# A change to a kernel

A Trainium2 kernel in Tile. Each change is traced through the code before it is run; then its result is given, and at the end why.

## The inputs

From the reference program:

~~~python
kernel_name = 'mk_gnn_preln_d4_gnn_r8_9b9afd'
~~~

The reference program's inputs, by name, type and shape:

~~~text
x: float32 [1250, 512]
src: int32 [20000]
dst: int32 [20000]
L0_gnn_W_l: float32 [512, 512]
L0_gnn_b_l: float32 [512]
L0_gnn_W_r: float32 [512, 512]
L0_gnn_gamma: float32 [512]
L0_gnn_beta: float32 [512]
L1_gnn_norm1_g: float32 [512]
L1_gnn_norm1_b: float32 [512]
L1_gnn_norm2_g: float32 [512]
L1_gnn_norm2_b: float32 [512]
L1_gnn_W_conv: float32 [512, 512]
L1_gnn_b_conv: float32 [512]
L1_gnn_Wq: float32 [512, 512]
L1_gnn_Wk: float32 [512, 512]
L1_gnn_Wv: float32 [512, 512]
L1_gnn_Wo: float32 [512, 512]
L1_gnn_proj: float32 [256, 64]
L2_gnn_Ws: float32 [8, 512, 64]
L2_gnn_Wb: float32 [8, 64]
L2_gnn_a_w: float32 [8, 128]
L2_gnn_a_b: float32 [8]
L3_gnn_W: float32 [512, 1536]
~~~

## The kernel

This version passes the check below. Parts that the changes do not touch are left out, as marked.

~~~python
from contextlib import ExitStack
import concourse.bass as bass
import concourse.tile as tile
from concourse import mybir
from concourse.masks import make_identity
from concourse._compat import with_exitstack
F32 = mybir.dt.float32
F32R = mybir.dt.float32r
F16 = mybir.dt.float16
BF16 = mybir.dt.bfloat16
I32 = mybir.dt.int32
AF = mybir.ActivationFunctionType
ALU = mybir.AluOpType
AX = mybir.AxisListType
PSUM = bass.MemoryType.PSUM
DRAM = bass.MemoryType.DRAM
N, D, E = 1250, 512, 20000
KD = D // 128
H, DH = 8, 64
VECS = ("b_l", "gamma", "beta", "n1g", "n1b", "n2g", "n2b", "b_conv")
NT = 10
TAIL = N - 9 * 128
NP = NT * 128
WN, NW = 10, 125
CAP, STEP = 256, 32
ROWS = (E - CAP) // STEP + 1
# ... lines 27 to 31 left out
STEEP = float(2.0 ** 100)
TINY = 1e-30
GS = 256.0
class Fast:
    def __init__(self, ctx, tc, a, dbg=None):
        self.ctx, self.tc, self.nc, self.a, self.dbg = ctx, tc, tc.nc, a, dbg
        nc = self.nc
        self.right = ctx.enter_context(ExitStack())
        self.wpool = self.right.enter_context(tc.tile_pool(name="wts", bufs=1, side="right"))
        self.cpool = self.right.enter_context(ExitStack())
        cp = self.cpool.enter_context(tc.tile_pool(name="cnt", bufs=1, side="right"))
        self.C = cp.tile([128, NT, N], F16, name="fC")
        dram = ctx.enter_context(tc.tile_pool(name="dram", bufs=1, space=DRAM))
        self.Ld = dram.tile([128, NT, N], F32, name="fLd")
        self.xd = dram.tile([128, NT, D], F32, name="fxd")
        self.degd = dram.tile([2, NW, WN], F32, name="fdegd")
        self.tabs = [dram.tile([ROWS, CAP], I32, name=f"tab_{n}") for n in ("dst", "src")]
        self.const = const = ctx.enter_context(tc.tile_pool(name="const", bufs=1))
        self.stat = ctx.enter_context(tc.tile_pool(name="stat", bufs=2))
        self.x = x = const.tile([128, NT, D], F32, name="fx")
# ... lines 52 to 66 stand in the diff
        self.first = first
        self.eps = const.tile([128, 1], F32, name="feps")
        nc.vector.memset(self.eps, EPS)
        self.ones = const.tile([128, 128], F32, name="fones")
        nc.vector.memset(self.ones, 1.0)
        self.tiny = const.tile([128, 1], F32, name="ftiny")
        nc.vector.memset(self.tiny, 2.0 ** -60)
        self.flags = const.tile([128, 8], F32, name="flags")
        nc.vector.memset(self.flags, 0.0)
        self.low = const.tile([128, 1], F32, name="low")
        nc.gpsimd.iota(self.low, pattern=[[0, 1]], base=0, channel_multiplier=WN,
                       allow_small_or_imprecise_dtypes=True)
        self.ident = const.tile([128, 128], F32, name="fident")
        make_identity(nc, self.ident)
    def dump(self, name, ap):
        if self.dbg and name in self.dbg:
            self.nc.sync.dma_start(self.dbg[name], ap)
    def load_x(self, b0, b1):
        rows = self.a["x"][: 9 * 128, :].rearrange("(b p) d -> p b d", p=128)
        self.nc.sync.dma_start(self.x[:, b0:b1, :], rows[:, b0:b1, :])
    def bank(self, ps, name):
        return ps.tile([128, 512], F32, tag="mm", name=name)
    def windows(self, pool, ps):
        nc = self.nc
        ff = pool.tile([1, ROWS], F32, name="first_f")
        nc.vector.tensor_copy(ff, self.first)
        one = pool.tile([128, 512], F32, name="one_row")
        nc.vector.memset(one, 1.0)
        lt = pool.tile([128, 512], F32, name="lt")
        cnt = pool.tile([128, 2], F32, name="cnt")
        for i, (c0, c1) in enumerate(((0, 512), (512, ROWS))):
            pf = self.bank(ps, f"pf_{i}")
            nc.tensor.matmul(pf[:NW, : c1 - c0], lhsT=self.ones[:1, :NW], rhs=ff[:, c0:c1], start=True, stop=True)
            nc.vector.scalar_tensor_tensor(lt[:NW, : c1 - c0], pf[:NW, : c1 - c0], self.low[:NW],
                                           one[:NW, : c1 - c0], op0=ALU.is_lt, op1=ALU.mult,
                                           accum_out=cnt[:NW, i : i + 1])
        nc.vector.tensor_scalar(cnt[:NW, 0:1], cnt[:NW, 0:1], cnt[:NW, 1:2], -1.0, op0=ALU.add, op1=ALU.add)
        nc.vector.tensor_scalar(cnt[:NW, 0:1], cnt[:NW, 0:1], 0.0, None, op0=ALU.max)
        idx = pool.tile([128, 1], I32, name="idx")
        nc.vector.tensor_copy(idx[:NW], cnt[:NW, 0:1])
        self.got = []
        for i, nm in enumerate(("dst", "src")):
            g = pool.tile([128, CAP], I32, name=f"got_{nm}")
            nc.gpsimd.indirect_dma_start(out=g[:NW], out_offset=None, in_=self.tabs[i],
                                         in_offset=bass.IndirectOffsetOnAxis(ap=idx[:NW, :1], axis=0))
            self.got.append(g)
    def codes(self, pool, keep, ps):
        nc = self.nc
# ... lines 115 to 122 stand in the diff
        valid = pool.tile([128, 1], F32, name="valid")
        nc.vector.memset(valid, 0.0)
        nc.vector.scalar_tensor_tensor(ok[:NW], rel[:NW], float(WN), ok[:NW], op0=ALU.is_lt, op1=ALU.mult,
                                       accum_out=valid[:NW])
        nc.vector.tensor_scalar(hi[:NW], src[:NW], 7, None, op0=ALU.arith_shift_right)
# ... lines 128 to 133 stand in the diff
                                           accum_out=deg[:NW, r : r + 1])
        rd = pool.tile([128, 2, WN], F32, name="rd")
        nc.vector.tensor_scalar(rd[:NW, 0, :], deg[:NW], 1.0, GS, op0=ALU.max, op1=ALU.mult)
# ... lines 137 to 157 stand in the diff
        nc.gpsimd.iota(ids, pattern=[[1, 128], [0, 4]], base=0, channel_multiplier=0,
                       allow_small_or_imprecise_dtypes=True)
        flat = codes.rearrange("p c w j -> p c (w j)")
        NG = (NW + 1) * 2 // 4
        for g0 in range(0, NG, 5):
            ng = min(5, NG - g0)
            oh = []
            for i, w in ((0, NT * WN), (1, 128)):
                t = pool.tile([128, 5, w, 4], F16, tag=f"oh{i}", name=f"oh{i}_{g0}", bufs=2)
# ... lines 167 to 169 left out
                oh.append(t)
            for w0 in range(g0 * 2, min(g0 * 2 + 10, NW), 5):
                pc = self.bank(ps, f"pc_{w0}")[:, : NT * 5 * WN].rearrange("p (a w r) -> p a w r", a=NT, w=5)
                for w in range(w0, w0 + 5):
                    for j in range(2):
                        c = 2 * w + j - 4 * g0
                        nc.tensor.matmul(pc[:, :, w - w0, :], lhsT=oh[1][:, c // 4, :, c % 4],
                                         rhs=oh[0][:, c // 4, :, c % 4].rearrange("p (a b) -> p a b", b=WN),
                                         start=(j == 0), stop=(j == 1))
                nc.scalar.copy(self.C[:, :, w0 * WN : (w0 + 5) * WN].rearrange("p a (w r) -> p a w r", r=WN), pc)
                yield
    def log_counts(self, s, pool):
        nc = self.nc
        t = pool.tile([128, N], F32, tag="lc", name=f"lc_{s}", bufs=3)
        nc.scalar.activation(t, self.C[:, s, :], AF.Ln, bias=self.tiny)
        nc.vector.scalar_tensor_tensor(t, t, 2.0 ** 90, t, op0=ALU.mult, op1=ALU.min)
        nc.sync.dma_start(self.Ld[:, s, :], t)
    def degrees(self, pool):
        t = pool.tile([128, 2, N], F32, name="frdeg")
# ... lines 189 to 199 stand in the diff
                nc.vector.tensor_scalar(raw[:, k, :], raw[:, k, :], scale[:, k : k + 1], None, op0=ALU.mult)
        hi = self.wpool.tile([128, KD, D], F32R, tag=slots[0], name=f"{name}_hi")
# ... lines 202 to 208 stand in the diff
        for g0, g1 in groups:
            n = g1 - g0
            mv = self.stat.tile([128, n, 2], F32, tag="mv", name=f"mv_{tag}{g0}")
            for b in range(g0, g1):
                st = self.stat.tile([128, 6], F32, tag="bnst", name=f"bnst_{tag}{b}", bufs=4)
                nc.vector.bn_stats(st, x[:, b, :])
                nc.vector.bn_aggr(mv[:, b - g0, :], st)
            rs = self.stat.tile([128, n], F32, tag="lnrs", name=f"lnrs_{tag}{g0}")
# ... lines 217 to 220 left out
            for b in range(g0, g1):
                h = pool.tile([128, D], F32, tag="hb", name=f"h_{tag}{b}", bufs=2)
                nc.scalar.activation(h, x[:, b, :], AF.Relu, scale=rs[:, b - g0 : b - g0 + 1],
                                     bias=nb[:, b - g0 : b - g0 + 1])
                yield b, h
    def transposed(self, h, b, hT, ps, tag):
        nc = self.nc
        pt = self.bank(ps, f"pt_{tag}{b}").rearrange("p (k n) -> p k n", k=KD)
        for k in range(KD):
            nc.tensor.transpose(pt[:, k, :], h[:, k * 128 : (k + 1) * 128], self.ident)
        c = slice(b * 128, (b + 1) * 128)
        nc.scalar.copy(hT[0][:, :, c], pt)
        nc.vector.tensor_sub(hT[1][:, :, c], pt, hT[0][:, :, c].bitcast(F32))
    def project(self, hT, b, w, ps, name):
        pp = self.bank(ps, name)
        c = slice(b * 128, (b + 1) * 128)
        n = 0
        for k in range(KD):
            for i, j in ((0, 0), (0, 1), (1, 0)):
                self.nc.tensor.matmul(pp, lhsT=hT[i][:, k, c], rhs=w[j][:, k, :], start=(n == 0),
                                      stop=(n == 3 * KD - 1))
                n += 1
        return pp
    def projectT(self, hT, w, f, ps, name, m=128):
        for c0, c1 in COLS:
            pp = self.bank(ps, f"{name}_{c0}")[:m, : c1 - c0]
# ... lines 247 to 253 left out
    def split16(self, pg, g, b, flag, name):
        nc = self.nc
        nc.scalar.mul(g[0][:, b, :], pg, GS)
        nc.vector.scalar_tensor_tensor(g[1][:, b, :], pg, GS, g[0][:, b, :], op0=ALU.mult, op1=ALU.subtract)
        junk = self.stat.tile([128, D], BF16, tag="junk", name=f"junk_{name}{b}")
        nc.scalar.activation(junk, pg, AF.Square, accum_out=flag[:, b : b + 1])
    def in_range(self, sq, i, scale):
        nc = self.nc
        m = self.stat.tile([128, 1], F32, tag="mxsq", name=f"mxsq_{i}")
        nc.vector.tensor_reduce(m, sq, AX.X, ALU.add)
        nc.vector.tensor_scalar(m, m, (65000.0 / scale) ** 2, None, op0=ALU.is_le)
        nc.vector.tensor_scalar(self.flags[:, i : i + 1], m, -1.0, 1.0, op0=ALU.mult, op1=ALU.add)
    def aggregate(self, g, f, ps, name):
        for c0, c1 in COLS:
            pa = self.bank(ps, f"{name}_{c0}")[:, : c1 - c0]
# ... lines 269 to 275 left out
    def stats(self, y, c, st):
        self.nc.vector.bn_stats(st[:, c, :], y[:, COLS[c][0] : COLS[c][1]])
    def new_stats(self, name):
        return self.stat.tile([128, 3, 6], F32, tag="bst", name=f"bst_{name}", bufs=6)
    def norm(self, st, name, gamma, beta, sc=None, sh=None):
        nc = self.nc
        mv = self.stat.tile([128, 2], F32, tag="bmv", name=f"bmv_{name}")
        nc.vector.bn_aggr(mv, st)
        if sc is None:
            sc = self.stat.tile([128, 1], F32, tag="bsc", name=f"bsc_{name}", bufs=8)
            sh = self.stat.tile([128, 1], F32, tag="bsh", name=f"bsh_{name}", bufs=8)
        nc.scalar.activation(sc, mv[:, 1:2], AF.Sqrt, bias=self.eps)
        nc.vector.reciprocal(sc, sc)
        nc.vector.tensor_mul(sc, sc, gamma)
        nc.vector.scalar_tensor_tensor(sh, mv[:, 0:1], sc, beta, op0=ALU.mult, op1=ALU.subtract)
        nc.vector.tensor_scalar(sh, sh, -1.0, None, op0=ALU.mult)
        return sc, sh
    def add_transposed(self, y, f, ps, name, func, sc, sh):
        nc = self.nc
        for c, (c0, c1) in enumerate(COLS):
            nc.scalar.activation(y[:, c0:c1], y[:, c0:c1], func, scale=sc, bias=sh)
            b0, b1 = 4 * c, min(4 * c + 4, NT)
            pz = self.bank(ps, f"{name}_{c}").rearrange("p (b n) -> p b n", b=4)
            for b in range(b0, b1):
                nc.tensor.transpose(pz[:, b - b0, :], y[:, b * 128 : (b + 1) * 128], self.ident)
            xf = self.x[:, b0:b1, f * 128 : (f + 1) * 128]
            nc.vector.tensor_add(xf, xf, pz[:, : b1 - b0, :])
    def layers01(self):
        tc, nc, a = self.tc, self.nc, self.a
        col = self.cols
        with ExitStack() as left, ExitStack() as right:
            def pool(stack, name, side="left", **kw):
                return stack.enter_context(tc.tile_pool(name=name, side=side, **kw))
            ps = pool(left, "ps01", bufs=8, space=PSUM)
            lp = pool(left, "l01", bufs=1)
            g = [lp.tile([128, NT, D], F16, name=f"g{i}") for i in range(2)]
            y = lp.tile([128, KD, NP], F32, name="yT")
            nc.gpsimd.memset(y[:, :, N:], 0.0)
            sq = lp.tile([128, 2, NT], F32, name="sq01")
            hp = pool(right, "hTp", side="right", bufs=1)
            hT = [hp.tile([128, KD, NP], F32R, name=f"hT{i}") for i in range(2)]
            def rows0(b):
                pg = self.project(hT, b, wl, ps, f"pg0_{b}")
                self.split16(pg, g, b, sq[:, 0, :], "g0")
            with tc.tile_pool(name="hbp", bufs=1) as hbp:
                with tc.tile_pool(name="cw", bufs=1) as cw:
                    self.windows(cw, ps)
                    wl = None
                    for b, h in self.layernorm_relu("l0", hbp):
                        self.transposed(h, b, hT, ps, "l0")
                        nc.gpsimd.tensor_add(self.x[:, b, :], self.x[:, b, :], h)
                        if b == 1:
                            wl = self.split_w(self.wl_raw, "wl", "CD")
                        if b >= 2:
                            rows0(b - 2)
                        if b == 5:
# ... lines 332 to 338 stand in the diff
                        rows0(b)
                    for f in range(KD):
                        for c0, c1, pp in self.projectT(hT, wr, f, ps, f"pr_{f}"):
# ... lines 342 to 347 stand in the diff
            rdeg, has = self.degrees(up)
            with tc.tile_pool(name="tmp0", bufs=2) as tp:
                def finish0(f, st):
                    sc, sh = self.norm(st, f"l0{f}", col["gamma"][:, f : f + 1], col["beta"][:, f : f + 1])
                    self.add_transposed(y[:, f, :], f, ps, f"pz0_{f}", AF.Relu, sc, sh)
                logs = iter(range(NT))
                todo = None
                for f in range(KD):
                    st = self.new_stats(f"l0{f}")
                    for got in self.aggregate(g, f, ps, f"pa0_{f}"):
                        if got is None:
                            continue
                        c0, c1, pa = got
                        t = tp.tile([128, 512], F32, tag="t", name=f"t0_{f}_{c0}")[:, : c1 - c0]
                        nc.vector.tensor_mul(t, pa, rdeg[:, c0:c1])
                        nc.vector.tensor_add(y[:, f, c0:c1], y[:, f, c0:c1], t)
                        self.stats(y[:, f, :], c0 // 512, st)
                        if c0 == 0 and todo is not None:
                            finish0(*todo)
                        if f < KD - 1:
                            for s in [next(logs, None)]:
# ... lines 369 to 376 stand in the diff
            wc_raw = self.load_w(a["W_conv"], "wconv", "B")
            wk, wq, wv = (self.load_w(a[n], n, t) for n, t in (("Wk", "C"), ("Wq", "D"), ("Wv", "E")))
            ap = pool(left, "att", bufs=1)
            att = Attention(self, ap, y)
            sts = [self.new_stats(f"l1a{k}") for k in range(KD)]
            with tc.tile_pool(name="hbp1", bufs=1) as hbp:
                for b, h in self.layernorm_relu("l1", hbp):
                    self.transposed(h, b, hT, ps, "l1")
                    c = slice(b * 128, (b + 1) * 128)
                    nc.gpsimd.tensor_add(y[:, :, c], hT[0][:, :, c].bitcast(F32), hT[1][:, :, c].bitcast(F32))
                    if b in (5, 9):
                        for k in range(KD):
                            self.stats(y[:, k, :], b // 5 - 1 if b == 5 else 1, sts[k])
                    if b >= 3:
                        att.project(ps, wq, wk, wv, b - 3)
                nc.sync.dma_start(self.xd, self.x)
            sc, sh = up.tile([128, KD], F32, name="sc1"), up.tile([128, KD], F32, name="sh1")
            for k in range(KD):
                self.stats(y[:, k, :], 2, sts[k])
                self.norm(sts[k], f"l1a{k}", col["n1g"][:, k : k + 1], col["n1b"][:, k : k + 1],
                          sc[:, k : k + 1], sh[:, k : k + 1])
            for i in range(7, 10):
                att.project(ps, wq, wk, wv, i)
            pcw = self.bank(ps, "pcw")
            for f in range(KD):
                for k in range(KD):
                    nc.tensor.matmul(pcw[:, f : f + 1], lhsT=wc_raw[:, k, f * 128 : (f + 1) * 128],
                                     rhs=sh[:, k : k + 1], start=(k == 0), stop=(k == KD - 1))
            cw = up.tile([128, KD], F32, name="cw")
            nc.vector.tensor_copy(cw, pcw[:, :KD])
            wc = self.split_w(wc_raw, "wconv", "AC", scale=sc)
            wo = self.load_w(a["Wo"], "Wo", "D")
            side = att.rest(ps, self, wo)
            for b in range(NT):
                pg = self.project(hT, b, wc, ps, f"pg1_{b}")
                self.split16(pg, g, b, sq[:, 1, :], "g1")
                for _ in range(3):
                    next(side, None)
            right.close()
            with tc.tile_pool(name="tmp1", bufs=2, side="right") as tp:
                def norm1(f):
                    at, st = att.outT[:, f, :], self.new_stats(f"l1b{f}")
                    nc.vector.tensor_add(y[:, f, :256], y[:, f, :256], at)
# ... lines 420 to 428 stand in the diff
                        for _ in range(2 if f == 0 else 1):
                            if not done and next(side, "end") == "end":
                                done = True
                                nc.sync.dma_start(self.x, self.xd)
                        if got is None:
                            continue
                        c0, c1, pa = got
                        n = c1 - c0
                        t = tp.tile([128, 512], F32, tag="t", name=f"t1_{f}_{c0}")[:, :n]
                        u = tp.tile([128, 512], F32, tag="u", name=f"u1_{f}_{c0}")[:, :n]
                        nc.vector.tensor_scalar(u, has[:, c0:c1], cw[:, f : f + 1], col["b_conv"][:, f : f + 1],
                                                op0=ALU.mult, op1=ALU.add)
                        nc.vector.tensor_mul(t, pa, rdeg[:, c0:c1])
# ... lines 442 to 453 stand in the diff
        tc, nc, a = self.tc, self.nc, self.a
        with ExitStack() as left:
            def pool(name, stack=left, **kw):
                return stack.enter_context(tc.tile_pool(name=name, **kw))
            gp = pool("gat", bufs=1)
            wx = gp.tile([128, NT, H, DH + 1], F32, name="wx")
            nc.gpsimd.memset(wx[:, :, :, DH:], 1.0)
            prow = [gp.tile([128, N], F32, name=f"prow{i}") for i in range(2)]
            pq = gp.tile([128, NT, 2, H], F32, name="pq")
            e1, e2, rho, bq = (gp.tile([128, NT, H], F32, name=n) for n in ("e1", "e2", "rho", "bq"))
            sel = gp.tile([H, H, 128], F32R, name="sel")
            nc.vector.tensor_copy(sel, self.ident[:H, :H, None].to_broadcast([H, H, 128]))
            rows = [gp.tile([64, N], F32R, name=f"prows{i}") for i in range(2)]
            def sources(hd, b0=0, b1=NT):
                if b0 == 0:
                    us[hd] = ([up.tile([128, NT, 2, DH + 1], F16, tag=f"u{i}", name=f"u{i}_{hd}") for i in range(2)],
                              [up.tile([128, NT, DH + 1], F16, tag=f"n{i}", name=f"n{i}_{hd}") for i in range(2)])
# ... lines 471 to 473 left out
                for i, e in enumerate((e1, e2)):
                    nc.gpsimd.tensor_mul(t[:, b, i, :], wx[:, b, hd, :],
                                         e[:, b, hd : hd + 1].to_broadcast([128, b1 - b0, DH + 1]))
                nc.scalar.copy(f[0][:, b], t[:, b])
# ... lines 478 to 480 left out
            def destination(hd, c, pool, tag):
# ... lines 482 to 486 left out
                nc.scalar.copy(prow[hd % 2][:, c0:c1], pb[:, : c1 - c0])
            us = {}
            up = pool("gu", bufs=2)
            with ExitStack() as inner:
# ... lines 491 to 493 left out
                ws_raw = self.load_w(a["WsR"], "ws", "A")
                other = self.wpool.tile([128, KD, D], F32, tag="E", name="rows_g")
                arow = [other[:, i, :] for i in range(2)]
                wb = t0.tile([128, D], F32, name="wbrow")
                for t, v in zip(arow + [wb], (a["a_l"], a["a_r"], a["Wb"])):
                    nc.sync.dma_start(t, bass.AP(tensor=v.tensor, offset=v.offset, ap=[[0, 128], [1, D]]))
# ... lines 500 to 503 left out
                nc.vector.tensor_reduce(bias, small[:, :DH], AX.X, ALU.add)
# ... lines 505 to 507 left out
                for k in range(KD):
                    for i in range(2):
                        d = other[:, 2 + i, :]
                        nc.gpsimd.tensor_mul(d, ws_raw[:, k, :], arow[i])
                        nc.vector.tensor_reduce(wa[:, k, 32 * i : 32 * i + H],
                                                d.rearrange("p (h e) -> p h e", h=H), AX.X, ALU.add)
# ... lines 514 to 517 left out
                ws = self.split_w(ws_raw, "ws", "CB")
                hT = [t0.tile([128, KD, NP], F32R, name=f"hT2{i}") for i in range(2)]
                sq = t0.tile([128, NT], F32, name="sq2")
                def rows2(b):
                    pw = self.project(hT, b, ws, ps, f"pwx_{b}")
                    nc.vector.tensor_add(wx[:, b, :, :DH], pw.rearrange("p (h e) -> p h e", h=H),
                                         wb.rearrange("p (h e) -> p h e", h=H))
                    junk = self.stat.tile([128, D], BF16, tag="junk", name=f"junk_wx{b}")
                    nc.scalar.activation(junk.rearrange("p (h e) -> p h e", h=H), wx[:, b, :, :DH], AF.Square,
# ... lines 527 to 545 left out
                for b0 in (0, 8):
                    nb = min(8, NT - b0)
                    pt = self.bank(ps, f"pqt{b0}").rearrange("p (b r) -> p b r", b=8)
# ... lines 549 to 576 left out
            tp = pool("g1", bufs=2)
# ... lines 578 to 653 left out
    def layer3(self, out):
        tc, nc, a = self.tc, self.nc, self.a
        with ExitStack() as left:
            def pool(name, stack=left, **kw):
                return stack.enter_context(tc.tile_pool(name=name, **kw))
# ... lines 659 to 668 left out
            with ExitStack() as inner:
                hp = pool("hTp3", inner, bufs=1, side="right")
# ... lines 671 to 673 left out
                def rows3(b):
                    pv = self.project(hT, b, self.w3v, ps, f"pv3_{b}")
# ... lines 676 to 683 left out
                for f in range(KD):
                    for c0, c1, pp in self.projectT(hT, self.w3q, f, ps, f"pq3_{f}"):
                        for i in range(2):
                            r, o = slice(i * 64, i * 64 + 64), slice((1 - i) * 64, (1 - i) * 64 + 64)
                            hi = qs[r, 2 * f + i, c0:c1]
# ... lines 689 to 693 left out
                for f in range(KD):
                    for c0, c1, pp in self.projectT(hT, w, f, ps, f"pk3_{f}"):
                        for i in range(2):
                            r = slice(i * 64, i * 64 + 64)
                            hi = khh[r, 2 * f + i, c0:c1]
# ... lines 699 to 706 left out
            tp = pool("l3t", bufs=2)
# ... lines 708 to 711 left out
            X, Y = NX * 128, NT - NX
# ... lines 713 to 715 left out
            lc, dens, xs, accs, ets, eys = {}, {}, {}, {}, {}, {}
            def block(i):
                lc[i] = tp.tile([128, N], F32, tag="lc", name=f"lc_{i}")
# ... lines 719 to 722 left out
            def scores(n, i, hd):
                hp, r, c = hd // 2, slice((hd % 2) * 64, (hd % 2) * 64 + 64), slice(i * 128, (i + 1) * 128)
# ... lines 725 to 741 left out
            def flip(n):
                e = es[n % 4]
                pt = ps_t.tile([128, Y, 128], F32, tag="t", name=f"pt3_{n}")
                for b in range(Y):
                    nc.tensor.transpose(pt[:, b, :], e[:, X + b * 128 : X + (b + 1) * 128], self.ident)
                y = eys[n] = tp.tile([128, 2, Y, 128], F16, tag="ey", name=f"ey_{n}", bufs=6)
                nc.vector.tensor_copy(y[:, 0], pt)
                nc.vector.tensor_sub(y[:, 1], pt, y[:, 0])
            def values(n, i, hd):
                et, ey = ets.pop(n), eys.pop(n)
# ... lines 752 to 754 left out
                for k, b in enumerate([*range(NX, NT), *range(NX)]):
                    w, bb = (et, b) if b < NX else (ey, b - NX)
                    for j, (u, z) in enumerate(((0, 0), (0, 1), (1, 0))):
                        nc.tensor.matmul(o, lhsT=w[:, u, bb, :], rhs=v[z][:, b, c], start=(k == 0 and j == 0),
                                         stop=(k == NT - 1 and j == 2))
                if hd == H - 1:
                    den, pa = dens.pop(i), accs.pop(i)
                    nc.vector.tensor_scalar(den, den, TINY, GS, op0=ALU.max, op1=ALU.mult)
                    nc.vector.reciprocal(den, den)
                    r = tp.tile([128, H, DH], F32, tag="r3", name=f"r3_{i}")
                    nc.vector.tensor_mul(r, pa, den[:, :, None].to_broadcast([128, H, DH]))
                    r = r.rearrange("p h e -> p (h e)")
                    nc.gpsimd.tensor_add(r, r, xs.pop(i))
                    n = TAIL if i == NT - 1 else 128
# ... lines 769 to 783 left out
    def verdict(self):
        tc, nc = self.tc, self.nc
        m = self.const.tile([128, 1], F32, name="anyflag")
        nc.vector.tensor_reduce(m, self.flags, AX.X, ALU.add)
        with tc.tile_pool(name="psv", bufs=1, space=PSUM) as ps:
            p = ps.tile([1, 1], F32, name="pflag")
            nc.tensor.matmul(p, lhsT=m, rhs=self.ones[:, :1], start=True, stop=True)
            f = self.const.tile([1, 1], I32, name="iflag")
            nc.vector.tensor_copy(f, p)
        return nc.values_load(f, min_val=0, max_val=1024)
def fast_stack(tc, a, out):
    with ExitStack() as ctx:
        f = Fast(ctx, tc, a)
# ... lines 797 to 800 left out
class Attention:
# ... lines 802 to 814 left out
        nc.vector.memset(self.va[:, :, :, DH:], 1.0)
        self.outT = pool.tile([128, KD, 256], F32, name="outT")
    def project(self, ps, wq, wk, wv, step):
        nc, hT = self.nc, self.hT
        if step < 8:
            w, t, n = ((wk, self.tk, "k"), (wq, self.tq, "q"))[step // 4]
            hp = step % 4
            pq = ps.tile([128, 512], F32, tag="mm", name=f"p{n}_{hp}")[:, :256]
            for k in range(KD):
                nc.tensor.matmul(pq, lhsT=w[:, k, hp * 128 : (hp + 1) * 128], rhs=hT[:, k, :256],
                                 start=(k == 0), stop=(k == KD - 1))
            nc.scalar.mul(t[:, hp, :], pq, float(DH) ** -0.25)
        else:
            j = step - 8
            pv = ps.tile([128, D], F32, tag="mm", name=f"pva_{j}")
            for k in range(KD):
                nc.tensor.matmul(pv, lhsT=hT[:, k, j * 128 : (j + 1) * 128], rhs=wv[:, k, :],
                                 start=(k == 0), stop=(k == KD - 1))
            nc.scalar.copy(self.va[:, j, :, :DH], pv.rearrange("p (h e) -> p h e", h=H))
    def rest(self, ps, fast, wo):
        nc, f = self.nc, self.f
        pool = self.pool
        uk = fast.x[:, :8, :].rearrange("p h (j m) -> p h j m", j=2)
        attn = fast.x[:, 8:, :]
        phis = fast.wpool.tile([128, 4, 2, 256], F32, tag="B", name="phis")
        other = fast.wpool.tile([128, 2, 1024], F32, tag="E", name="attscratch")
# ... lines 841 to 844 left out
        for n, t in (("k", self.tk), ("q", self.tq)):
# ... lines 846 to 849 left out
            for hp in range(KD):
                for j in range(2):
                    nc.tensor.matmul(pdg[:, j, 2 * hp : 2 * hp + 2], lhsT=sq[:, hp, j * 128 : (j + 1) * 128],
# ... lines 853 to 865 left out
        def phi(u, bias, name):
# ... lines 867 to 870 left out
            nc.vector.tensor_scalar(o, o, 1.0 / 16.0, KEPS, op0=ALU.mult, op1=ALU.add)
            return o
        km = one([128, H, 2], "km")
        for hd in range(H):
            pu = features(self.tk, hd, f"puk_{hd}")
            nc.scalar.copy(uk[:, hd, :, :], pu)
# ... lines 877 to 890 left out
        nc.tensor.transpose(pk, km[:, :, 0], f.ident)
# ... lines 892 to 894 left out
        nc.vector.tensor_scalar(kdiag, f.ident[:H, :H], kmx, None, op0=ALU.mult)
        yield
        pkb = ps.tile([128, H], F32, tag="mm", name="pkb")
        nc.tensor.matmul(pkb, lhsT=f.ones[:H, :], rhs=kdiag, start=True, stop=True)
# ... lines 899 to 935 left out
        for k in range(KD):
            pt = ps.tile([128, 2, 128], F32, tag="mm", name=f"paT_{k}")
# ... lines 938 to 952 left out
MAXN, MF = 256, 256
# ... lines 954 to 956 left out
def gnn_stack(ctx: ExitStack, tc: tile.TileContext, a, out: bass.AP):
    nc = tc.nc
    const = ctx.enter_context(tc.tile_pool(name="const", bufs=1))
    vecs = ctx.enter_context(tc.tile_pool(name="vecs", bufs=5))
    wpool = ctx.enter_context(tc.tile_pool(name="wpool", bufs=3))
    stat = ctx.enter_context(tc.tile_pool(name="stat", bufs=2))
# ... lines 963 to 970 left out
    ident = const.tile([128, 128], F32, name="ident")
    make_identity(nc, ident)
    ones = const.tile([128, 128], F32, name="ones")
# ... lines 974 to 978 left out
    C = const.tile([P, NB, N], F32, name="C")
    rdeg = const.tile([P, NB], F32, name="rdeg")
    has = const.tile([P, NB], F32, name="has")
    def load_w(w, name):
        t = wpool.tile([128, KD, D], F32, tag="w", name=name)
        nc.sync.dma_start(t, w.rearrange("(k p) e -> p k e", p=128))
        return t
# ... lines 986 to 988 left out
        nc.scalar.dma_start(t, bass.AP(tensor=v.tensor, offset=v.offset, ap=[[0, P], [1, n]]))
# ... lines 990 to 993 left out
    def layernorm_relu(dst, tag):
        mv = stat.tile([P, NB, 2], F32, tag="mv", name=f"mv_{tag}")
        for b in range(NB):
            st = stat.tile([P, 6], F32, tag="bnst", name=f"bnst_{tag}{b}", bufs=4)
# ... lines 998 to 1007 left out
    def transpose_block(o, b, hT, psum, tag):
        pt = psum.tile([128, KD, 128], F32, tag="mm", name=f"pt_{tag}{b}")
# ... lines 1010 to 1012 left out
    def center_batch(y, get, scr, psum, gamma, tag):
# ... lines 1014 to 1018 left out
        pv = psum.tile([P, D], F32, tag="mm", name=f"pv_{tag}")
# ... lines 1020 to 1025 left out
        nc.scalar.activation(g, pv, AF.Sqrt, bias=eps[:P], scale=1.0 / N)
# ... lines 1027 to 1038 left out
    def project(hT, cols, w, psum, name, tag="mm"):
        pp = psum.tile([P, D], F32, tag=tag, name=name)
        for k in range(KD):
            nc.tensor.matmul(pp, lhsT=hT[:, k, cols], rhs=w[:, k, :], start=(k == 0), stop=(k == KD - 1))
        return pp
    def nodes(b):
        return slice(b * P, (b + 1) * P)
    wr = load_w(a["W_rT"], "wr")
    wl = load_w(a["W_lT"], "wl")
    b_l = load_row(a["b_l"], "b_l")
    gamma = load_row(a["gamma"], "gamma")
    beta = load_row(a["beta"], "beta")
    with tc.tile_pool(name="oh", bufs=12) as ohp, tc.tile_pool(name="idx", bufs=1) as idxp, \
            tc.tile_pool(name="ps_c", bufs=2, space=PSUM) as ps_c:
# ... lines 1053 to 1076 left out
    with tc.tile_pool(name="act", bufs=3) as act, tc.tile_pool(name="scr", bufs=2) as scr, \
            tc.tile_pool(name="ps1", bufs=5, space=PSUM) as ps1:
# ... lines 1079 to 1087 left out
        nc.vector.tensor_scalar(has, pd, 1.0, None, op0=ALU.min)
# ... lines 1089 to 1098 left out
        wq = load_w(a["Wq"], "wq")
# ... lines 1100 to 1105 left out
        wk = load_w(a["Wk"], "wk")
# ... lines 1107 to 1114 left out
        n2g, n2b = load_row(a["n2g"], "n2g"), load_row(a["n2b"], "n2b")
# ... lines 1116 to 1143 left out
    with tc.tile_pool(name="gat", bufs=1) as gat, tc.tile_pool(name="gdram", bufs=1, space=DRAM) as gdram:
# ... lines 1145 to 1165 left out
        with tc.tile_pool(name="g0", bufs=2) as g0, tc.tile_pool(name="ps20", bufs=3, space=PSUM) as ps2:
# ... lines 1167 to 1179 left out
        with tc.tile_pool(name="g1", bufs=2) as g1, tc.tile_pool(name="ps2", bufs=2, space=PSUM) as ps2:
# ... lines 1181 to 1185 left out
            for b in range(NB):
# ... lines 1187 to 1195 left out
                for hd in range(H):
                    junk = g1.tile([P, N], F32, tag="junk", name=f"junk_{b}_{hd}")
# ... lines 1198 to 1209 left out
        with tc.tile_pool(name="g2", bufs=2) as g2, tc.tile_pool(name="ps3", bufs=2, space=PSUM) as ps3:
# ... lines 1211 to 1244 left out
            todo = None
            for hd in range(H):
                if hd + 1 < H:
                    load_rb(hd + 1)
                for s in range(NB):
# ... lines 1250 to 1252 left out
                    todo = hd, s
            weights(*todo)
    with tc.tile_pool(name="l3", bufs=1) as l3:
# ... lines 1256 to 1258 left out
        with tc.tile_pool(name="l3a", bufs=2) as l3a, tc.tile_pool(name="ps4", bufs=2, space=PSUM) as ps4:
# ... lines 1260 to 1262 left out
            for b, o in layernorm_relu(hblk3, "l3"):
                transpose_block(o, b, hT, ps4, "l3")
                pv = project(hT, nodes(b), w3[2], ps4, f"pv3_{b}")
                nc.vector.tensor_copy(v[:, b, :], pv)
            for w, t, sc in ((w3[0], qT, float(DH) ** -0.5), (w3[1], kT, 1.0)):
                for hp in range(H // 2):
                    pq = ps4.tile([128, 1536], F32, tag="big", name=f"pqk_{hp}")
# ... lines 1270 to 1275 left out
        with tc.tile_pool(name="l3b", bufs=2) as l3b, \
                tc.tile_pool(name="ps_s", bufs=1, space=PSUM) as ps_s, \
                tc.tile_pool(name="ps_t", bufs=3, space=PSUM) as ps_t, \
                tc.tile_pool(name="ps_o", bufs=2, space=PSUM) as ps_o:
# ... lines 1280 to 1337 left out
def attention(tc, a, h, y, room, wq, wk, load_w, ident, ones, half, project, ps1):
    nc = tc.nc
    NT = MAXN // 128
    sc = float(DH) ** -0.25
    with tc.tile_pool(name="att", bufs=1) as att, tc.tile_pool(name="att2", bufs=2) as att2:
# ... lines 1343 to 1383 left out
        wv = load_w(a["Wv"], "wv")
# ... lines 1385 to 1498 left out
~~~

## The check

Each version is built for the chip and then run in the instruction-level simulator with its race detector on. The run must end, and the outputs must be finite and agree with the reference within bounds. A version can fail by a data race, a semaphore race, a deadlock, NaN or inf, wrong values, a read of memory that it has not written, or a refusal by the build. The simulator fills memory that was never written with NaN and refuses most reads of bytes that still belong to an earlier tile. Tile gives a tile its slot at its first write; tiles of one tag take their slots in the order in which the code first writes them, while other ready work may be reordered; a deadlock over slots is found when the kernel is built. The race detector takes semaphore waits and drains, with what follows from them, as order. Queue order serves between TensorE's matmuls and transposes, except in the row-tile case below; on another engine it does not order a compute instruction's write after an earlier compute instruction's read, whatever the distance. It also counts as data races, when nothing orders them, two engines on one PSUM bank and 32-partition quadrant, reads included; two matmuls from different row tiles of one tiling mode into one bank and quadrant; and two Pool instructions in which different Q7 cores both read or both write the same 16 partitions, the cores being counted from each operand's start partition. A wait on an engine's compute instruction covers its earlier compute instructions. Most reads of SBUF or PSUM bytes last written under another tensor's name are refused, padding included.

## Change 1, to the kernel above

~~~diff
--- before.py
+++ after.py
@@ -52,15 +52,16 @@
         first = self.wpool.tile([1, ROWS], I32, tag="E", name="first_i")
         cols = const.tile([128, 8, KD], F32, name="cols")
         v, q = a["dst"], nc.sync
-        q.dma_start(first, bass.AP(tensor=v.tensor, offset=v.offset, ap=[[0, 1], [STEP, ROWS]]))
-        self.load_x(0, 2)
-        self.wl_raw = self.load_w(a["W_lT"], "wl", "A")
+        self.load_x(0, 1)
+        self.load_x(1, 2)
         self.load_x(2, 5)
-        for t, n in zip(self.tabs, ("dst", "src")):
-            q.dma_start(t, bass.AP(tensor=a[n].tensor, offset=a[n].offset, ap=[[STEP, ROWS], [1, CAP]]))
+        self.wl_raw = self.load_w(a["W_lT"], "wl", "A", 2)
         self.load_x(5, 9)
         nc.vector.memset(x[96:, 9, :], 0.0)
         q.dma_start(x[:TAIL, 9, :], a["x"][9 * 128 :, :])
+        q.dma_start(first, bass.AP(tensor=v.tensor, offset=v.offset, ap=[[0, 1], [STEP, ROWS]]))
+        for t, n in zip(self.tabs, ("dst", "src")):
+            q.dma_start(t, bass.AP(tensor=a[n].tensor, offset=a[n].offset, ap=[[STEP, ROWS], [1, CAP]]))
         self.wr_raw = self.load_w(a["W_rT"], "wr", "B")
         q.dma_start(cols, a["cols"])
         self.cols = {n: cols[:, i, :] for i, n in enumerate(VECS)}
@@ -115,8 +116,9 @@
         dst, src = self.got
         def wide(name, dt=F32):
             return pool.tile([128, CAP], dt, name=name)
-        rel, ok, hi, lo = wide("rel"), wide("ok"), wide("hi", I32), wide("lo", I32)
-        lof, hif, junk = wide("lof"), wide("hif"), wide("junkw")
+        rel, ok = (keep.tile([128, CAP], F32, name=n) for n in ("rel", "ok"))
+        hi, lo = wide("hi", I32), wide("lo", I32)
+        lof, hif = wide("lof"), wide("hif")
         nc.vector.tensor_copy(rel[:NW], dst[:NW])
         nc.vector.tensor_scalar(rel[:NW], rel[:NW], self.low[:NW], None, op0=ALU.subtract)
         nc.vector.tensor_scalar(ok[:NW], rel[:NW], 0.0, None, op0=ALU.is_ge)
@@ -128,6 +130,27 @@
         nc.vector.tensor_scalar(lo[:NW], src[:NW], 127, None, op0=ALU.bitwise_and)
         nc.vector.tensor_copy(lof[:NW], lo[:NW])
         nc.vector.tensor_copy(hif[:NW], hi[:NW])
+        self.edges = rel, ok
+        code, off = wide("code"), wide("off")
+        nc.vector.scalar_tensor_tensor(code[:NW], hif[:NW], float(WN), rel[:NW], op0=ALU.mult, op1=ALU.add)
+        nc.vector.tensor_scalar(off[:NW], ok[:NW], -1.0, 8192.0, op0=ALU.add, op1=ALU.mult)
+        nc.vector.tensor_add(code[:NW], code[:NW], off[:NW])
+        codes = keep.tile([128, 2, NW + 1, 2], F16, name="codes")
+        nc.vector.memset(codes[:, :, NW:, :], -1.0)
+        pt = self.bank(ps, "pcodes").rearrange("p (i j w) -> p i j w", i=2, j=2)
+        for i, t in enumerate((code, lof)):
+            for j in range(2):
+                nc.tensor.transpose(pt[:, i, j, :NW], t[:NW, j * 128 : (j + 1) * 128], self.ident[:NW, :NW])
+        for i in range(2):
+            nc.scalar.copy(codes[:, i, :NW, :].rearrange("p w j -> p j w"), pt[:, i, :, :NW])
+        pv = self.bank(ps, "pvalid")
+        nc.tensor.matmul(pv[:, :1], lhsT=self.ones, rhs=valid, start=True, stop=True)
+        nc.vector.tensor_scalar(self.flags[:, 0:1], pv[:, :1], float(E), None, op0=ALU.not_equal)
+        return codes
+    def count_degrees(self, pool):
+        nc = self.nc
+        rel, ok = self.edges
+        junk = pool.tile([128, CAP], F32, name="junkw")
         deg = pool.tile([128, WN], F32, name="deg")
         for r in range(WN):
             nc.vector.scalar_tensor_tensor(junk[:NW], rel[:NW], float(r), ok[:NW], op0=ALU.is_equal, op1=ALU.mult,
@@ -137,21 +160,6 @@
         nc.vector.reciprocal(rd[:NW, 0, :], rd[:NW, 0, :])
         nc.vector.tensor_scalar(rd[:NW, 1, :], deg[:NW], 1.0, None, op0=ALU.min)
         nc.sync.dma_start(self.degd.rearrange("i w r -> w i r"), rd[:NW])
-        nc.vector.scalar_tensor_tensor(rel[:NW], hif[:NW], float(WN), rel[:NW], op0=ALU.mult, op1=ALU.add)
-        nc.vector.tensor_scalar(ok[:NW], ok[:NW], -1.0, 8192.0, op0=ALU.add, op1=ALU.mult)
-        nc.vector.tensor_add(rel[:NW], rel[:NW], ok[:NW])
-        codes = keep.tile([128, 2, NW + 1, 2], F16, name="codes")
-        nc.vector.memset(codes[:, :, NW:, :], -1.0)
-        pt = self.bank(ps, "pcodes").rearrange("p (i j w) -> p i j w", i=2, j=2)
-        for i, t in enumerate((rel, lof)):
-            for j in range(2):
-                nc.tensor.transpose(pt[:, i, j, :NW], t[:NW, j * 128 : (j + 1) * 128], self.ident[:NW, :NW])
-        for i in range(2):
-            nc.scalar.copy(codes[:, i, :NW, :].rearrange("p w j -> p j w"), pt[:, i, :, :NW])
-        pv = self.bank(ps, "pvalid")
-        nc.tensor.matmul(pv[:, :1], lhsT=self.ones, rhs=valid, start=True, stop=True)
-        nc.vector.tensor_scalar(self.flags[:, 0:1], pv[:, :1], float(E), None, op0=ALU.not_equal)
-        return codes
     def counts(self, pool, ps, codes):
         nc = self.nc
         ids = pool.tile([128, 128, 4], F16, name="ids")
@@ -189,11 +197,13 @@
         d = self.degd
         self.nc.sync.dma_start(t, bass.AP(tensor=d.tensor, offset=d.offset, ap=[[0, 128], [N, 2], [1, N]]))
         return t[:, 0, :], t[:, 1, :]
-    def load_w(self, w, name, slot):
+    def load_w(self, w, name, slot, pieces=1):
         t = self.wpool.tile([128, KD, D], F32, tag=slot, name=name)
-        self.nc.sync.dma_start(t, w.rearrange("(k p) e -> p k e", p=128))
+        w, n = w.rearrange("(k p) e -> p k e", p=128), KD // pieces
+        for k in range(0, KD, n):
+            self.nc.sync.dma_start(t[:, k : k + n, :], w[:, k : k + n, :])
         return t
-    def split_w(self, raw, name, slots, scale=None):
+    def split_w(self, raw, name, slots, scale=None, eng=None):
         nc = self.nc
         if scale is not None:
             for k in range(KD):
@@ -202,7 +212,7 @@
         lo = self.wpool.tile([128, KD, D], F32R, tag=slots[1], name=f"{name}_lo")
         for k in range(0, KD, 2):
             nc.scalar.copy(hi[:, k : k + 2, :], raw[:, k : k + 2, :])
-            nc.vector.tensor_sub(lo[:, k : k + 2, :], raw[:, k : k + 2, :], hi[:, k : k + 2, :].bitcast(F32))
+            (eng or nc.vector).tensor_sub(lo[:, k : k + 2, :], raw[:, k : k + 2, :], hi[:, k : k + 2, :].bitcast(F32))
         return hi, lo
     def layernorm_relu(self, tag, pool, groups=((0, 1), (1, 2), (2, 4), (4, 6), (6, 8), (8, 10))):
         nc, x = self.nc, self.x
@@ -332,7 +342,7 @@
                             codes = self.codes(cw, lp, ps)
                 with tc.tile_pool(name="cb", bufs=1) as cb:
                     cnt = self.counts(cb, ps, codes)
-                    wr = self.split_w(self.wr_raw, "wr", "EA")
+                    wr = self.split_w(self.wr_raw, "wr", "EA", eng=nc.gpsimd)
                     for b in (8, 9):
                         next(cnt)
                         next(cnt)
@@ -342,6 +352,8 @@
                             nc.scalar.activation(y[:, f, c0:c1], pp, AF.Identity, bias=col["b_l"][:, f : f + 1])
                             next(cnt, None)
                             next(cnt, None)
+                        if f == 0:
+                            self.count_degrees(cb)
                     for _ in cnt:
                         pass
             up = pool(left, "up", bufs=1)
@@ -369,8 +381,6 @@
                                 if s is not None:
                                     self.log_counts(s, tp)
                     todo = f, st
-                for s in logs:
-                    self.log_counts(s, tp)
                 finish0(*todo)
                 self.in_range(sq[:, 0, :], 1, GS)
             self.dump("x1", self.x)
@@ -420,9 +430,11 @@
                     nc.vector.tensor_scalar(y[:, f, 256:N], y[:, f, 256:N], at[:, 255:256], None, op0=ALU.add)
                     for c in range(3):
                         self.stats(y[:, f, :], c, st)
-                    sc, sh = self.norm(st, f"l1b{f}", col["n2g"][:, f : f + 1], col["n2b"][:, f : f + 1])
+                    norms[f] = self.norm(st, f"l1b{f}", col["n2g"][:, f : f + 1], col["n2b"][:, f : f + 1])
+                def add1(f):
+                    sc, sh = norms.pop(f)
                     self.add_transposed(y[:, f, :], f, ps, f"pz1_{f}", AF.Identity, sc, sh)
-                todo = []
+                todo, norms = [], {}
                 done = False
                 for f in range(KD):
                     for got in self.aggregate(g, f, ps, f"pa1_{f}"):
@@ -442,12 +454,17 @@
                         nc.vector.tensor_add(t, t, u)
                         nc.vector.scalar_tensor_tensor(y[:, f, c0:c1], t, 0.0, y[:, f, c0:c1],
                                                        op0=ALU.max, op1=ALU.add)
+                        if norms:
+                            add1(next(iter(norms)))
                         if done and todo:
                             norm1(todo.pop(0))
                     todo.append(f)
                 assert done
+                for f in norms.copy():
+                    add1(f)
                 for f in todo:
                     norm1(f)
+                    add1(f)
                 self.in_range(sq[:, 1, :], 2, GS)
             self.dump("x2", self.x)
     def layer2(self):
~~~

### Trace

**Step 1. Hunks in order.**
- Constructor: `load_x(0, 2)` is split in two; `wl_raw` is loaded with `pieces=2`; the loads of `first` (wpool tag E) and of `tabs` move behind the x loads.
- `codes`: `rel`, `ok` move to `keep` (pool `lp`); new `code`, `off`; the code block moves up; the degree loop becomes `count_degrees`, with `junkw`, `deg`, `rd` in the pool passed in.
- `load_w`: slices over k. `split_w`: optional engine for the low part.
- `layers01`, first part: `wr` is split with `eng=nc.gpsimd`; `self.count_degrees(cb)` is called at f == 0.
- Layer 0 loop: `for s in logs: self.log_counts(s, tp)` is removed.
- Layer 1: `norm1` stores scale and shift in `norms`; `add1` performs the transposes later.

**Step 2. Reordered loads.** Does anything read `first` or `tabs` before it is written? `windows` does `tensor_copy(ff, self.first)`, and its gathers read `self.tabs[i]`; both are traced after the constructor, so each read depends on a load already traced. Is tag E now out of order? `first` is still first written in the constructor. `wr_hi` takes E much later, after the copy into `ff`. No slot cycle appears.

**Step 3. `load_w` with pieces.** KD = 4. With pieces=2, n = 2: k = 0 writes `t[:, 0:2, :]`, k = 2 writes `t[:, 2:4, :]`. With pieces=1, n = 4: one trip over the whole tile. Every byte is written once under the tile's name.

**Step 4. `codes`.** `code = hif*10 + rel` on 125 partitions. `off = (ok - 1) * 8192` is 0 for a valid edge and -8192 otherwise, so the sum equals the old in-place value. `hif` and `lof` are written just above. Only `code[:NW]` is read by the transposes. `rel` and `ok` now survive unchanged, which the degree loop needs. The matmul into `pvalid` reads all 128 rows of `valid`, which was memset. Values and shapes agree.

**Step 5. `count_degrees`.** Are `rel` and `ok` still alive? They sit in `keep`, which is `lp` at the call `self.codes(cw, lp, ps)`; `lp` stays on the `left` stack, while `cw` has closed. Ten trips, r = 0 to 9, write `deg[:NW, r]` by `accum_out`. Row 0 of `rd` is then max(deg,1)*256 and its reciprocal, and row 1 is min(deg,1). The DMA to `degd` is traced before `rdeg, has = self.degrees(up)`, so that DRAM read has its writer. `lp` grows by two tiles of 1 KiB; a total cannot be formed from the printed lines.

**Step 6. Pool engine in `split_w`.** The operands are `lo`, `raw` and `hi.bitcast(F32)`, all wpool tiles in SBUF, so the Trainium skill's ban on GpSimd access to PSUM is not met. `lo` of `wr` takes slot A, held by `wl_raw`, whose last readers are the `wl` split traced at b == 1. The cross-engine waits belong to tile dependencies. `hi` is written by ScalarE before the subtraction reads it. Nothing fails here.

**Step 7. The removed log loop.** Do the calls left inside the loop cover all blocks? `logs = iter(range(NT))` with NT = 10 yields 0 to 9. The only consumer left is:
`if f < KD - 1:` / `for s in [next(logs, None)]:` / `self.log_counts(s, tp)`.
It stands after `if got is None: continue`, so it takes one value per real column chunk.

How many chunks? The definition of `COLS` is left out, but its uses fix it. `new_stats` allocates `[128, 3, 6]`, filled at `c0 // 512`. In `add_transposed`, `b0 = 4 * c` and `min(4 * c + 4, NT)` cover ten blocks with c = 0, 1, 2; a fourth would begin at 12. So there are three chunks.

By hand: f = 0 takes s = 0, 1, 2; f = 1 takes 3, 4, 5; f = 2 takes 6, 7, 8; f = 3 is excluded by `f < KD - 1`. Nine calls. The value 9 stays in the iterator, and the removed loop was what consumed it.

**Step 8. What s = 9 would have written.** `log_counts` ends with `self.nc.sync.dma_start(self.Ld[:, s, :], t)`. `Ld` is a DRAM tile `[128, NT, N]`, so `Ld[:, 9, :]`, 128 × 1250 floats, is left unwritten. No other printed line writes `Ld`, and all of `layers01` is printed between the text and the diff.

Who reads it? `block(i)` makes `lc[i] = tp.tile([128, N], F32, tag="lc", ...)`, and its filling lines 719 to 722 are left out. The shape is that of one `Ld` block. The row handling `n = TAIL if i == NT - 1 else 128` shows that layer 3 runs through i = 9, whose 98 live rows need the log counts. `Ld` exists only to carry these logs to later layers, because `C` is in a pool to be closed. An unseen later writer of block 9 cannot be excluded, but nothing printed points to one.

**Step 9. Layer 1 deferral.** `norms` is created before the loop that uses it. `norm1` runs only when `done`, after `nc.sync.dma_start(self.x, self.xd)` has been traced, and `add1` comes after `norm1`, so the addition into `self.x` falls on restored data. The next chunk pops the entry; at the end `norms.copy()` allows popping, and the remaining `todo` gets `norm1` and then `add1`. At most a few of the 8 `bsc` and `bsh` slots are alive. Each f is added exactly once.

**Step 10. Weighing.** Steps 2 to 6 and 9 leave no fault. Step 7 leaves one independent of schedule: block 9 of `Ld` has no writer, and the layer that fetches the log counts for the last 98 nodes is expected to read it. The memory there is NaN fill, so the fault should show either as a read of unwritten DRAM or, if the copy is allowed, as NaN in the scores. The forecast names the unwritten read as met first, with NaN second.

Verdict before the run: it reads memory that it has not written, or goes out of bounds (chance of passing: 4 in 100).

### Result

The version produced NaN or inf.

~~~text
NonfiniteError: fLd_64 has 160000 nan elements, 100%
~~~

## Trying a fix

Steps 7 and 8 found this fault. The 160000 NaN elements of fLd_64 are 128 × 1250, one block of `Ld`, matching the never-written `Ld[:, 9, :]`. Restoring the deleted drain of `logs` supplies that write whatever the chunk count is.

~~~diff
--- before.py
+++ after.py
@@ -382,4 +382,6 @@
                                     self.log_counts(s, tp)
                     todo = f, st
+                for s in logs:
+                    self.log_counts(s, tp)
                 finish0(*todo)
                 self.in_range(sq[:, 0, :], 1, GS)
~~~

The nine calls inside the loop leave s = 9, and the restored loop writes it while `C` and `tp` are still open. It adds no new tag: `lc` already has three buffers. The remaining risk is a fault that the NaN hid. The trace found none there, so a pass is likely. Chance of passing: 91 in 100.

The patched version passed the check.

The pass confirms that the missing drain was the whole fault and that it hid no second one. It does not test the rest of the change piece by piece, and the patched version was not run on a chip. The patch cures the fault by supplying the lost write, and gives up only the deletion of the loop. Dropping the guard `if f < KD - 1:` instead would also reach s = 9, since `next(logs, None)` tolerates extra calls.

## Why change 1 failed

The rule comes from the code: every block of `Ld` needs one `log_counts` call, because that method's last line is the only printed writer of `Ld`. Before the change, the loop `for s in logs:` took whatever the chunk loop had left in the iterator, so the number of chunks did not matter.

A chip would be harmed too: without that call the code never writes those bytes, so the read would return whatever DRAM held (not run).

The trace in hindsight. Steps 7 and 8 hold and decide the case: the first counts the calls, the second names the block left unwritten. On form, step 10 said "the unwritten read as met first, with NaN second"; the run reported a nonfinite error on `fLd_64`, which is the unwritten block seen as NaN.

Step 7 inferred three chunks because `COLS` and part of `aggregate` are left out. Step 8 guessed the reader from the shape of `lc`. The message settles the doubt that mattered: a whole block of `Ld` is read while it still holds the NaN fill, so no unseen line fills it. It names neither the block nor the layer that reads it, so that it is block 9 rests on the chunk count of step 7, and the reader stays a guess from lines left out. The pass of the patched version agrees with that count but does not prove it, since the restored loop writes every block left over.

To carry over. When a change deletes the loop that drains an iterator, count the calls that remain against the number of blocks the buffer holds: here 3 × 3 = 9 calls for `NT` = 10 left one block unwritten.
